# A change to a kernel

A Trainium2 kernel in raw Bass. Each change is traced through the code before it is run; then its result is given, and at the end why.

## The inputs

From the reference program:

~~~python
kernel_name = 'mk_seq_preln_d1_jaxref_r4_f90dc3'
~~~

The reference program's inputs, by name, type and shape:

~~~text
L0_attn_x: float32 [4, 1024, 256]
L0_attn_time_maa_k: float32 [1, 1, 256]
L0_attn_time_maa_v: float32 [1, 1, 256]
L0_attn_time_maa_r: float32 [1, 1, 256]
L0_attn_time_maa_g: float32 [1, 1, 256]
L0_attn_time_decay: float32 [16, 1]
L0_attn_time_faaaa: float32 [16, 1]
L0_attn_Wr: float32 [256, 256]
L0_attn_Wk: float32 [256, 256]
L0_attn_Wv: float32 [256, 256]
L0_attn_Wg: float32 [256, 256]
L0_attn_Wo: float32 [256, 256]
L0_attn_ln_w: float32 [256]
L0_attn_ln_b: float32 [256]
L0_ffn_gate_w: float32 [8, 256]
L0_ffn_w1: float32 [8, 256, 896]
L0_ffn_w2: float32 [8, 896, 256]
L0_ffn_w3: float32 [8, 256, 896]
~~~

## The kernel

This version passes the check below. Parts that the changes do not touch are left out, as marked.

~~~python
from contextlib import ExitStack
import numpy as np
import concourse.bass as bass
from concourse import mybir
F32 = mybir.dt.float32
F32R = mybir.dt.float32r
I32 = mybir.dt.int32
U32 = mybir.dt.uint32
ALU = mybir.AluOpType
ACT = mybir.ActivationFunctionType
AX_X = mybir.AxisListType.X
P = 128
B, T, C = 4, 1024, 256
NTOK = B * T
H = 16
N = C // H
KT = C // P
Q = P
TPS = 2
W = TPS * Q
STEPS = NTOK // W
SPB = T // W
HG = 4
NG = H // HG
GPS = TPS * NG
HGS = NG
# ... lines 27 to 30 left out
E = 8
F = 896
FT = F // P
CAP = T * 2 // E * 5 // 4
SLOTS = B * CAP
# ... lines 36 to 41 left out
RING = 7
ROWS = 3
# ... lines 44 to 69 left out
class At:
# ... lines 71 to 77 left out
    def count(self, per=1, more=0):
        v = per * self.const + more
        return v if self.reg is None else self.reg * per + v
    def wait(self, eng, sem, per=1, more=0):
        v = self.count(per, more)
        if self.reg is None:
            if v > 0:
                eng.wait_ge(sem, v)
        else:
            assert per * (self.least + self.const) + more > 0
            eng.wait_ge(sem, v)
            if eng in At.alone:
                eng.sem_inc(At.alone[eng], 1)
    def valid(self, n):
        return self.reg is not None or 0 <= self.const < n
class Chain:
    def __init__(self, eng, sem):
        self.eng, self.sem, self.n = eng, sem, 0
# ... lines 96 to 103 left out
    def reset(self):
        if self.n:
# ... lines 106 to 112 stand in the diff
        def tensors(ctx):
            def sb(name, shape, dt=F32):
                return ctx.enter_context(nc.sbuf_tensor(name, shape, dt))
            def ps(name, shape):
                return ctx.enter_context(nc.psum_tensor(name, shape, F32))
            return sb, ps
        sems = {}
        def sem(name):
            if name not in sems:
                sems[name] = persist.enter_context(nc.semaphore(name))
            return sems[name]
        At.alone = {nc.sync: sem("sp_waited"), nc.gpsimd: sem("pool_waited")}
        sb, _ = tensors(persist)
        kept = Kept(nc, sb)
        split = [Split(sb, 0)]
        wraw = [sb(f"wraw{k}", [P, NW]) for k in range(2)]
# ... lines 129 to 135 stand in the diff
            split.append(Split(sb2, 1))
            second = phase_b(nc, sb2, ps2, ctx, sem, ident, split, wraw, w1, w2, w3, taken, disp, out, kept)
# ... lines 138 to 184 left out
        self.w2 = sb(f"w2_{k}", [P, FT, 2, C], F32R)
# ... lines 186 to 189 left out
def raw_piece(raw, m, q):
    if m < 2:
        return raw[:, q * WPC:(q + 1) * WPC]
    return raw[:].rearrange("p (f c) -> p f c", c=C)[:, :, q * (C // WP):(q + 1) * (C // WP)]
def expert_views(w1, w3, w2):
    return [w1.rearrange("e (k p) f -> e p k f", p=P), w3.rearrange("e (k p) f -> e p k f", p=P),
            w2.rearrange("e (j p) c -> e p j c", p=P) if w2 is not None else None]
# ... lines 197 to 204 stand in the diff
    lnb_sb = sb("lnb_sb", [P, KT])
    lam_row = sb("lam_row", [P, H])
    lam_ch = sb("lam_ch", [P, KT])
    u_sb = sb("u_sb", [P, H])
# ... lines 209 to 216 left out
    ones = sb("ones", [P, P])
# ... lines 218 to 232 left out
    EH = ST // 2
# ... lines 234 to 237 left out
    var1 = sb("var1", [P, TPS])
    rstd1 = sb("rstd1", [P, TPS])
    shift1 = sb("shift1", [P, TPS])
    xn = sb("xn", [P, TPS, C])
    xT = [sb(f"xT{k}", [P, KT, W + 1]) for k in range(2)]
# ... lines 243 to 256 left out
    zg = sb("zg", [P, KT, W])
    x1 = [sb(f"x1_{k}", [P, TPS, C]) for k in range(2)]
# ... lines 259 to 261 left out
    var2 = sb("var2", [P, TPS])
# ... lines 263 to 269 stand in the diff
    lrec = sb("lrec", [P, TPS])
# ... lines 271 to 273 left out
    before = [sb(f"before{r}", [P, TPS + 1, E]) for r in range(2)]
# ... lines 275 to 277 left out
    slot_i = [sb(f"slot_i{k}", [P, TPS, 2], I32) for k in range(ROWS)]
    pX = ps("pX", [P, KT, W])
    pA = ps("pA", [P, KT, W])
# ... lines 281 to 291 stand in the diff
    x_in = [sem(f"x_in{k}") for k in range(RING)]
    maa_in, late_in, decay_in = sem("maa_in"), sem("late_in"), sem("decay_in")
# ... lines 294 to 297 left out
    xt_done, xT_ready, xcol_ready = sem("xt_done"), sem("xT_ready"), sem("xcol_ready")
# ... lines 299 to 306 left out
    attm_ready, intra_done = [[sem(f"{n}{g}") for g in range(HGS)] for n in ("attm_ready", "intra_done")]
    ysq_ready, ssum_done, yn_ready = sem("ysq_ready"), sem("ssum_done"), sem("yn_ready")
    y_ready, grlog_ready, grstd_ready = sem("y_ready"), sem("grlog_ready"), sem("grstd_ready")
# ... lines 310 to 316 stand in the diff
    taken_ready = sem("taken_ready")
# ... lines 318 to 320 left out
    turned, xh_ready, xl_ready = sem("turned"), sem("xh_ready"), sem("xl_ready")
# ... lines 322 to 328 stand in the diff
    NPIECE, PIECE0 = 3 * WP, 4
    TAIL = STEPS - 1
    def wait(eng, s, n):
        if n > 0:
            eng.wait_ge(s, n)
# ... lines 334 to 339 left out
    early_p3 = [pY[:, :, :].rearrange("p a b -> p (a b)"), early_turned[1]]
    early_cols = slice(EARLY_T.start * P, EARLY_T.stop * P)
    def on_sync(sp):
        def load_x(b):
# ... lines 344 to 356 stand in the diff
            for h in range(2):
                first = e * SLOTS + h * EH * P
                sp.dma_start(disp[first:first + EH * P, :].rearrange("(p t) c -> p (t c)", p=P),
                             empty.rearrange("p t c -> p (t c)")).then_inc(empty_out, 16)
        def first_weights(m):
            if m != 1:
                sp.wait_ge(empty_out, 16 * 2 * E)
            if m == 2:
                sp.wait_ge(wlo_ready, WP)
            sp.dma_start(wraw[m % 2][:].rearrange("p (k f) -> p k f", k=KT if m < 2 else FT),
                         first_w[m][0]).then_inc(w_in[m % 2], 16)
        for b in range(STEPS):
            sp.wait_ge(x1_ready, b + 1)
            sp.dma_start(out_view[b], x1[b % 2][:]).then_inc(x1_out[b % 2], 16)
# ... lines 371 to 374 left out
            if b == EARLY_B + 2:
                for k in range(ROWS):
                    sp.wait_ge(sent[k], SENT * len(range(k, EARLY_B + 1, ROWS)))
                sp.dma_start(kept.xtok[:, EARLY_T, :], early_rows).then_inc(rows_in, 16)
        for k in range(2):
            sp.wait_ge(x1_out[k], 16 * STEPS // 2)
    def on_gpsimd(pool):
        chain = Chain(pool, pool_chain)
# ... lines 383 to 388 left out
        chain.add(nc.gpsimd.affine_select(out=cut_off[:], in_=cut_off[:], compare_op=ALU.is_gt, fill=FAR,
                                          base=0, pattern=[[1, Q]], channel_multiplier=-1))
# ... lines 391 to 414 left out
        def norm(b, ready, mv, nmean, var, rstd, shift, used, out_ready):
            pool.wait_ge(ready, b + 1)
            pool.wait_ge(set_pool, 1)
            chain.add(nc.gpsimd.tensor_scalar(nmean[:], mv[:, :, 0], -1.0, None, ALU.mult))
            chain.link(nc.gpsimd.tensor_scalar(var[:], mv[:, :, 1], LN_EPS, None, ALU.add))
            wait(pool, used, b)
            chain.link(nc.gpsimd.tensor_tensor(rstd[:], var[:], mhalf[:, 0:TPS], ALU.pow))
# ... lines 422 to 431 stand in the diff
                wait(pool, across_done, TPS * b)
                if b == 0:
                    pool.wait_ge(set_act, 3)
                nc.gpsimd.tensor_tensor(
                    r_dec[:].rearrange("p k (t i) -> p k t i", i=Q), rT[:].rearrange("p k (t i) -> p k t i", i=Q),
                    rdecay[:].unsqueeze(2).to_broadcast([P, KT, TPS, Q]), ALU.mult).then_inc(rdec_ready, 1)
        def mixed_g(b):
            if 0 <= b < STEPS:
# ... lines 440 to 446 left out
                nc.gpsimd.tensor_tensor(mixed[3][:], mixed[3][:], xT[b % 2][:, :, 1:], ALU.add).then_inc(mixed_ready[3], 1)
        def weight_low(i):
            if 0 <= i < NPIECE:
                m, q = i // WP, i % WP
                pool.wait_ge(whi_ready, i + 1)
                nc.gpsimd.tensor_tensor(split.piece(1, m, q), raw_piece(wraw[m % 2], m, q), split.piece(0, m, q).bitcast(F32),
                                        ALU.subtract).then_inc(wlo_ready, 1)
        def scatter(b, tiles=range(TPS)):
            if 0 <= b < STEPS:
                r = b % ROWS
                if tiles[0] == 0:
                    if b == 0:
                        pool.wait_ge(empty_out, 16 * 2 * E)
                    wait(pool, sent[r], SENT * (b // ROWS))
                    pool.wait_ge(xn2_ready, b + 1)
# ... lines 462 to 464 left out
                for t in tiles:
                    for k in range(2):
                        nc.gpsimd.indirect_dma_start(
                            disp, bass.IndirectOffsetOnAxis(ap=slot_i[r][:, t, k:k + 1], axis=0),
                            row[r][:, t, :], None,
                            bounds_check=E * SLOTS - 1, oob_is_err=False).then_inc(sent[r], 16)
        def gated(b):
            if 0 <= b < STEPS:
# ... lines 473 to 478 stand in the diff
            nc.gpsimd.tensor_copy(kept.index[:, EARLY_T], kept.xtok[:, EARLY_T, ROW - 1].bitcast(I32)).then_inc(index_early, 1)
        for c in range(-3, TAIL):
# ... lines 481 to 496 left out
            chain.reset()
# ... lines 498 to 506 stand in the diff
        chain.reset()
        early_index()
        norm2(15)
        weight_low(11)
# ... lines 511 to 514 left out
    def on_scalar(act):
        for dst, src in ((lam_row, decay_row), (lam_ch, decay_ch)):
            nc.scalar.dma_start(dst[:], src).then_inc(decay_in, 16)
        act.wait_ge(decay_in, 32)
        nc.scalar.activation(lam_row[:], lam_row[:], ACT.Exp)
        nc.scalar.activation(lam_ch[:], lam_ch[:], ACT.Exp).then_inc(set_act, 1)
        def mask_table():
            act.wait_ge(set_dve, 1)
            nc.scalar.activation(dmask[:], dmask[:], ACT.Exp).then_inc(set_act, 1)
        def decay_tables():
            for k in range(KT):
                nc.scalar.activation(rdecay[:, k, :], colf[:], ACT.Exp, scale=lam_ch[:, k:k + 1])
            nc.scalar.activation(kdecay[:], lam_row[:], ACT.Exp, scale=rest[:, 0:1])
            nc.scalar.activation(sdecay[:], lam_ch[:], ACT.Exp, scale=-float(Q)).then_inc(set_act, 1)
        def normed2(b):
# ... lines 530 to 536 stand in the diff
                ins.then_inc(xn2_ready, 1)
        def receptance(b):
            if 0 <= b < STEPS:
                act.wait_ge(proj_done[0], b + 1)
                wait(act, rdec_ready, b)
                nc.scalar.copy(rT[:], pA[:]).then_inc(rT_ready, 1)
# ... lines 543 to 551 left out
        def key(b):
            if 0 <= b < STEPS:
                act.wait_ge(proj_done[1], b + 1)
# ... lines 555 to 565 stand in the diff
                    act.wait_ge(intra_done[g], TPS * (b + 1))
                wait(act, yn_ready, b)
                nc.scalar.copy(y[:], pY[:]).then_inc(y_ready, 1)
        def square_y(b):
            if 0 <= b < STEPS:
                for g in range(HGS):
                    act.wait_ge(intra_done[g], TPS * (b + 1))
                wait(act, ssum_done, b)
# ... lines 574 to 583 stand in the diff
                act.wait_ge(proj_done[2], b + 1)
                for g in range(HGS):
# ... lines 586 to 591 left out
        def normed1(b):
            if 0 <= b < STEPS:
                act.wait_ge(rstd1_ready, b + 1)
                wait(act, xt_done, b)
                for t in range(TPS):
                    ins = nc.scalar.activation(xn[:, t, :], x_ring[:, b % RING, t, :], ACT.Identity,
                                               scale=rstd1[:, t:t + 1], bias=shift1[:, t:t + 1])
                ins.then_inc(xn_ready, 1)
        def group_log(b):
            if 0 <= b < STEPS:
# ... lines 602 to 605 left out
                nc.scalar.activation(grstd[:], pX[:], ACT.Ln, scale=1.0 / N, bias=gn_eps[:, 0:1]).then_inc(grlog_ready, 1)
        def group_rstd(b):
            if 0 <= b < STEPS:
                act.wait_ge(grlog_ready, b + 1)
                nc.scalar.activation(grstd[:], grstd[:], ACT.Exp, scale=-0.5).then_inc(grstd_ready, 1)
        def weight_high(i):
            if 0 <= i < NPIECE:
                m, q = i // WP, i % WP
                act.wait_ge(w_in[m % 2], 16 * (m // 2 + 1))
                nc.scalar.copy(split.piece(0, m, q), raw_piece(wraw[m % 2], m, q)).then_inc(whi_ready, 1)
        def turned1(b):
            if 0 <= b < STEPS:
# ... lines 618 to 623 stand in the diff
                act.wait_ge(xT_ready, b + 1)
                for k in range(4):
                    wait(act, mixed_ready[k], b)
                nc.scalar.copy(xT[(b + 1) % 2][:, :, 0:1], xT[b % 2][:, :, W:W + 1]).then_inc(xcol_ready, 1)
# ... lines 628 to 632 left out
        def scaled(b):
            if 0 <= b < STEPS:
                act.wait_ge(yn_ready, b + 1)
                if b == 0:
                    act.wait_ge(late_in, 16 * NLATE)
                wait(act, zg_ready, b)
                for k in range(KT):
                    ins = nc.scalar.activation(z[:, k, :], yn[:, k, :], ACT.Identity,
                                               scale=lnw_sb[:, k:k + 1], bias=lnb_sb[:, k:k + 1])
                ins.then_inc(z_ready, 1)
        def early_hi(i):
            act.wait_ge(turned, i + 1)
            nc.scalar.copy(kept.xh[:, i, early_cols], early_turned[i]).then_inc(xh_ready, 1)
        def early_gate(f):
            act.wait_ge(h_done, f + 1)
            wait(act, hid_ready, f - 1)
            nc.scalar.activation(kept.gated[f % 2][:], early_p1[f % 2], ACT.Silu).then_inc(gated_ready, 1)
        def early_hidden_hi(f):
# ... lines 651 to 661 stand in the diff
            normed2(c - 2)
# ... lines 663 to 666 left out
            key(c + 1)
# ... lines 668 to 711 stand in the diff
    def on_vector(dve):
        chain = Chain(dve, dve_chain)
# ... lines 714 to 720 left out
        def decay_logs():
# ... lines 722 to 725 left out
            nc.vector.tensor_tensor(dmask[:], lam_row[:].unsqueeze(2).to_broadcast([P, H, Q]),
                                    lag[:].unsqueeze(1).to_broadcast([P, H, Q]), ALU.mult).then_inc(set_dve, 1)
        def center_v():
            dve.wait_ge(proj_in[2], 16)
            wv4 = WV.rearrange("p k (h n) -> p (k h) n", n=N)
# ... lines 731 to 736 stand in the diff
                                 axis=AX_X).then_inc(set_dve, 1)
# ... lines 738 to 743 left out
        def bonus(half):
            dve.wait_ge(late_in, 16 * NLATE)
# ... lines 746 to 750 left out
        def stats1(b):
            if 0 <= b < STEPS:
                dve.wait_ge(x_in[b % RING], 16 * (b // RING + 1))
# ... lines 754 to 760 left out
        def shifted(b):
            if 0 <= b < STEPS:
                xt = xT[b % 2]
                wait(dve, xcol_ready, b)
                dve.wait_ge(xT_ready, b + 1)
# ... lines 766 to 768 left out
                nc.vector.tensor_tensor(diff[:], xt[:, :, 0:W], xt[:, :, 1:], ALU.subtract).then_inc(diff_ready, 1)
# ... lines 770 to 779 left out
        def decayed_k(b):
            if 0 <= b < STEPS:
# ... lines 782 to 785 left out
                nc.vector.tensor_tensor(k_dec[:].rearrange("p t (h n) -> p t h n", n=N),
                                        p_k.rearrange("p t (h n) -> p t h n", n=N),
                                        kdecay[:].unsqueeze(1).unsqueeze(3).to_broadcast([P, TPS, H, N]),
                                        ALU.mult).then_inc(kdec_ready, 1)
        def mask(b, t, g):
            if 0 <= b < STEPS:
                dve.wait_ge(att_done, TPS * b + t + 1)
                wait(dve, intra_done[g], TPS * b + t)
                nc.vector.tensor_tensor(attm[g][:], pS[:, :, g // 2, g % 2, :], group_mask(g), ALU.mult).then_inc(attm_ready[g], 1)
        def masked_kv(b):
            if 0 <= b < STEPS:
                dve.wait_ge(kv_done, b + 1)
                wait(dve, state_ready, TPS * b)
                nc.vector.tensor_tensor(
                    kvm[:].rearrange("p t c (a n) -> p (t c) a n", a=2), p_kv.rearrange("p t c (a n) -> p (t c) a n", a=2),
                    parity[:].unsqueeze(1).unsqueeze(3).to_broadcast([P, TPS * KT, 2, N]), ALU.mult).then_inc(kvm_ready, 1)
# ... lines 802 to 810 left out
        def state_b(b):
            if 0 <= b < STEPS:
                dve.wait_ge(state_ready, TPS * b + 1)
                dve.wait_ge(across_done, TPS * b + 1)
                if b % SPB == SPB - 1:
                    nc.vector.memset(state[0][:], 0.0).then_inc(state_ready, 1)
                    return
                for k in range(KT):
                    ins = nc.vector.scalar_tensor_tensor(state[0][:, k, :], state[1][:, k, :], sdecay[:, k:k + 1], kvm[:, 1, k, :],
                                                         ALU.mult, ALU.add)
                ins.then_inc(state_ready, 1)
        def normed_y(b):
            if 0 <= b < STEPS:
                dve.wait_ge(grstd_ready, b + 1)
                dve.wait_ge(y_ready, b + 1)
                wait(dve, z_ready, b)
                nc.vector.tensor_tensor(yn[:], y[:], grstd[:], ALU.mult).then_inc(yn_ready, 1)
        def residual(b):
            if 0 <= b < STEPS:
# ... lines 830 to 836 stand in the diff
                wait(dve, rstd2_ready, b)
                for t in range(TPS):
                    chain.add(nc.vector.bn_stats(st2[:, t, :], x1[b % 2][:, t, :]))
                chain.sync()
                for t in range(TPS):
                    ins = nc.vector.bn_aggr(mv2[:, t, :], st2[:, t, :])
# ... lines 843 to 855 stand in the diff
                for t in range(TPS):
                    chain.add(nc.vector.max(two[:, t, :], prob[:, t, :]))
                chain.sync()
                chain.link(nc.vector.memset(two[:, :, 2:8], -2.0))
                for t in range(TPS):
                    chain.add(nc.vector.match_replace(mark[:, t, :], two[:, t, :], prob[:, t, :], -1.0))
                chain.sync()
                wait(dve, count_done, b - 1)
                chain.link(nc.vector.tensor_scalar(took[b % 2][:], mark[:], 0.0, None, ALU.is_lt))
        def tally(b):
            if 0 <= b < STEPS:
                r = b % 2
                last = b % SPB == SPB - 1
                chain.link(nc.vector.tensor_tensor(before[r][:, 1, :], before[r][:, 0, :], took[r][:, 0, :], ALU.add))
                following = before[r][:, 2, :] if last else before[1 - r][:, 0, :]
                wait(dve, count_done, b)
                nc.vector.tensor_tensor(following, before[r][:, 1, :], took[r][:, 1, :], ALU.add).then_inc(took_ready, 1)
                dve.wait_ge(took_ready, b + 1)
        def slots(b):
            if 0 <= b < STEPS:
# ... lines 876 to 889 left out
                wait(dve, sent[b % ROWS], SENT * (b // ROWS))
                nc.vector.tensor_copy(slot_i[b % ROWS][:], slot_top[:, :, 0:2]).then_inc(slot_ready, 1)
# ... lines 892 to 895 left out
        def early_weight():
            dve.wait_ge(rows_in, 16)
            nc.vector.tensor_scalar(kept.weight[:, EARLY_T], kept.xtok[:, EARLY_T, C], 1.0, None, ALU.mult).then_inc(weight_early, 1)
        def early_hidden(f):
            dve.wait_ge(gated_ready, f + 1)
            wait(dve, hl_ready, f - 1)
            nc.vector.tensor_tensor(kept.hid[f % 2][:], kept.gated[f % 2][:], early_p3[f % 2], ALU.mult).then_inc(hid_ready, 1)
        def early_hidden_lo(f):
            dve.wait_ge(hh_ready, f + 1)
            nc.vector.tensor_tensor(kept.hl[:, f, :], kept.hid[f % 2][:], kept.hh[:, f, :].bitcast(F32),
                                    ALU.subtract).then_inc(hl_ready, 1)
        for c in range(-3, TAIL):
# ... lines 908 to 915 left out
            mask(c, 1, 2)
# ... lines 917 to 928 stand in the diff
            decayed_k(c + 1)
            if c == -1:
                bonus(1)
            best_two(c - 2)
# ... lines 933 to 944 left out
        normed_y(14)
        mask(15, 1, 0)
# ... lines 947 to 996 stand in the diff
            for m in range(KT):
                for c in range(KT):
                    ins = nc.tensor.matmul(dst[:, m, :], w_in_sb[k][:, c, m * P:(m + 1) * P], mixed[k][:, c, :],
# ... lines 1000 to 1052 left out
        def scores(b, t):
            for c in range(KT):
                for d in range(BANDS):
                    band = slice(d * 2 * N, (d + 1) * 2 * N)
                    ins = nc.tensor.matmul(pS[:, d, c], kT[band, c, t * Q:(t + 1) * Q], r_pair[band, c, :, t * Q:(t + 1) * Q],
                                           start=True, stop=True)
# ... lines 1059 to 1065 stand in the diff
        def scores_b(b):
            if 0 <= b < STEPS:
                pe.wait_ge(attm_ready[HGS - 1], TPS * b + 1)
                scores(b, 1)
        def across(b, t):
            if 0 <= b < STEPS:
                wait(pe, state_ready, TPS * b + t)
# ... lines 1073 to 1078 stand in the diff
                        ins = nc.tensor.matmul(pY[band, c, t * Q:(t + 1) * Q], state[t][band, c, :], r_dec[band, c, t * Q:(t + 1) * Q],
                                               start=(t == 0 and c == 0), stop=False, skip_group_check=True)
                ins.then_inc(across_done, 1)
        def within(b, t, g):
            if 0 <= b < STEPS:
                c, e = g // 2, g % 2
                pe.wait_ge(attm_ready[g], TPS * b + t + 1)
# ... lines 1086 to 1090 left out
                ins.then_inc(intra_done[g], 1)
        def group_sums(b):
# ... lines 1093 to 1098 stand in the diff
                    ins = nc.tensor.matmul(pX[:, k, :], blockdiag[:], ysq[:, k, :], start=True, stop=True)
                ins.then_inc(ssum_done, 1)
        def project_o(b):
# ... lines 1102 to 1128 stand in the diff
            if 0 <= b < STEPS:
                r = b % 2
                n = TPS + (b % SPB == SPB - 1)
                pe.wait_ge(took_ready, b + 1)
                pe.wait_ge(attm_ready[HGS - 1], min(TPS * b + 8, TPS * STEPS))
                nc.tensor.matmul(pS[:, 1, 0, 0, 0:n * E], ones[:], before[r][:, 0:n, :].rearrange("p t e -> p (t e)"), start=True, stop=False)
                nc.tensor.matmul(pS[:, 1, 0, 0, 0:TPS * E], tri[:], took[r][:].rearrange("p t e -> p (t e)"),
                                 start=False, stop=True).then_inc(count_done, 1)
# ... lines 1137 to 1146 left out
        def early_up(f):
            if f == 0:
                pe.wait_ge(xl_ready, KT)
                pe.wait_ge(wlo_ready, 2 * WP)
                pe.wait_ge(attm_ready[HGS - 1], TPS * STEPS)
# ... lines 1152 to 1154 left out
            for m, dst in ((0, early_p1[f % 2]), (1, early_p3[f % 2])):
                for kt in range(KT):
                    wcut = slice(kt * F + f * P, kt * F + (f + 1) * P)
                    nc.tensor.matmul(dst, split.up[0][m][:, wcut], kept.xh[:, kt, early_cols], start=(kt == 0), stop=False)
# ... lines 1159 to 1164 stand in the diff
            turn1(c + 1)
            project_g(c)
# ... lines 1167 to 1176 left out
            within(c, 1, 1)
# ... lines 1178 to 1189 stand in the diff
                project_v(c + 1)
# ... lines 1191 to 1200 left out
        within(15, 1, 0)
# ... lines 1202 to 1226 stand in the diff
    return on_sync, on_gpsimd, on_scalar, on_vector, on_tensor
def phase_b(nc, sb, ps, ctx, sem, ident, split, wraw, w1, w2, w3, taken, disp, out, kept):
    xtok, xh, xl, gated, hid = kept.xtok, kept.xh, kept.xl, kept.gated, kept.hid
# ... lines 1230 to 1235 left out
    p1, p3, py, pt = [[banks_in_order[f"{n}{k}"] for k in range(2)] for n in ("p1_", "p3_", "py", "pt")]
# ... lines 1237 to 1244 left out
    sent = [sem(f"sent{k}") for k in range(ROWS)]
# ... lines 1246 to 1249 left out
    TB = 2 * NCH - 1
# ... lines 1251 to 1286 left out
    def bank_of(i, n):
        _, ks, ts = BANKS[i]
        w = len(ts) * P
        src = pt[n % 2][:, 0:len(ks) * w].rearrange("p (k s) -> p k s", k=len(ks))
# ... lines 1291 to 1297 left out
    def on_sync(sp):
# ... lines 1299 to 1305 left out
        def load_weights(e, m):
# ... lines 1307 to 1309 left out
            dst = wraw[k][:].rearrange("p (k f) -> p k f", k=KT if m < 2 else FT)
# ... lines 1311 to 1323 left out
    def on_gpsimd(pool):
# ... lines 1325 to 1350 left out
        def first(e):
# ... lines 1352 to 1382 left out
    def on_scalar(act):
# ... lines 1384 to 1391 left out
        def turn_hi(e, i):
            u = e.const % 2
            src, cut = bank_of(i, TB * u + i)
# ... lines 1395 to 1474 left out
        def first(e):
# ... lines 1476 to 1509 left out
    def on_vector(dve):
        def turn_lo(e, i):
            src, cut = bank_of(i, TB * (e.const % 2) + i)
            e.wait(dve, xh_ready, TB, i + 1)
            nc.vector.tensor_tensor(xl[cut], src, xh[cut].bitcast(F32), ALU.subtract).then_inc(xl_ready, 1)
        def keep_weight(e):
# ... lines 1516 to 1519 left out
            src = xtok[:, :, col] if e.reg is None else xtok[:, :, bass.ds(col, 1)].squeeze(2)
# ... lines 1521 to 1587 left out
        def first(e):
# ... lines 1589 to 1620 left out
    def on_tensor(pe):
        def turn(e, i):
# ... lines 1623 to 1626 left out
            src, _ = bank_of(i, n)
# ... lines 1628 to 1649 left out
        def down(e, t, taken_with=None, skipped=0):
# ... lines 1651 to 1659 left out
            w2, to = split[e.const % 2].w2, py[j % 2]
# ... lines 1661 to 1698 left out
        def first(e):
# ... lines 1700 to 1759 left out
def kernel(**inputs):
# ... lines 1761 to 1765 left out
    att = "L0_attn_"
    arrays = {
        "x": a[att + "x"].reshape(NTOK, C),
        "maa": np.stack([by_channel(a[att + "time_maa_" + k]) for k in "rkvg"], axis=1),
        "decay_row": np.broadcast_to(a[att + "time_decay"].reshape(1, H), (P, H)),
# ... lines 1771 to 1777 stand in the diff
    }
# ... lines 1779 to 1785 left out
~~~

## The check

Each version is built for the chip and then run in the instruction-level simulator with its race detector on. The run must end, and the outputs must be finite and agree with the reference within bounds. A version can fail by a data race, a semaphore race, a deadlock, NaN or inf, wrong values, a read of memory that it has not written, or a refusal by the build. The simulator fills memory that was never written with NaN and refuses most reads of bytes that still belong to an earlier tile.

## Change 1, to the kernel above

~~~diff
--- before.py
+++ after.py
@@ -106,7 +106,7 @@
             self.sync()
             self.eng.sem_inc(self.sem, -self.n)
             self.n = 0
-def build(nc, x, maa, decay_row, decay_ch, u_row, wrT, wkT, wvT, wgT, woT, lnw, lnb, gateT, w1, w2, w3, out):
+def build(nc, x, maa, decay_row, decay_ch, u_row, wrT, wkT, wvT, wgT, woT, wo, lnw, lnb, gateT, w1, w2, w3, out):
     disp = nc.dram_tensor("disp", [E * SLOTS, ROW], F32).ap()
     persist = ExitStack()
     with persist:
@@ -129,7 +129,7 @@
         ident = sb("ident", [P, P])
         taken = sb("taken", [P, E], I32)
         with ExitStack() as ctx:
-            first = phase_a(nc, *tensors(ctx), ctx, sem, ident, x, maa, decay_row, decay_ch, u_row, (wrT, wkT, wvT, wgT, woT),
+            first = phase_a(nc, *tensors(ctx), ctx, sem, ident, x, maa, decay_row, decay_ch, u_row, (wrT, wkT, wvT, wgT, woT, wo),
                             lnw, lnb, gateT, disp, out, split[0], wraw, expert_views(w1, w3, w2), taken, kept)
         with ExitStack() as ctx:
             sb2, ps2 = tensors(ctx)
@@ -197,8 +197,8 @@
 def phase_a(nc, sb, ps, ctx, sem, ident, x, maa, decay_row, decay_ch, u_row, weights, lnw, lnb, gateT, disp, out,
             split, wraw, first_w, taken, kept):
     x_ring = sb("x_ring", [P, RING, TPS, C])
-    w_in_sb = [t[:] for t in kept.w_in_sb] + [sb("w_in_sb4", [P, KT, C])[:]]
-    WV, WO = w_in_sb[2], w_in_sb[4]
+    w_in_sb = [t[:] for t in kept.w_in_sb]
+    WV, WO = w_in_sb[2], sb("w_o", [P, KT, C + E])
     gate_sb = sb("gate_sb", [P, KT, E])
     maa_sb = sb("maa_sb", [P, 4, KT])
     lnw_sb = sb("lnw_sb", [P, KT])
@@ -263,7 +263,10 @@
     rstd2 = sb("rstd2", [P, TPS])
     shift2 = sb("shift2", [P, TPS])
     row = [sb(f"row{k}", [P, TPS, ROW]) for k in range(ROWS)]
-    x2T = sb("x2T", [P, KT, W])
+    std_all = sb("std_all", [P, STEPS, TPS])
+    xg = [sb(f"xg{k}", [P, TPS, E]) for k in range(2)]
+    logit = sb("logit", [P, TPS, E])
+    nbias = sb("nbias", [P, TPS])
     nlmax = sb("nlmax", [P, TPS])
     lexp = sb("lexp", [P, TPS, E])
     lsum = sb("lsum", [P, TPS])
@@ -281,11 +284,12 @@
     pB = ps("pB", [P, KT, W])
     pY = ps("pY", [P, KT, W])
     pS = ps("pS", [P, BANDS, KT, 2, Q])
-    pX_tok = pX[:, :, :].rearrange("p a b -> p (a b)").rearrange("p (t c) -> p t c", t=TPS)
+    p_o = [pX[:, :, :].rearrange("p a b -> p (a b)")[:, 0:C + E], pS[:, 2].rearrange("p k e i -> p (k e i)")[:, 0:C + E]]
+    p_gsum = pY[:, 0, 0:E]
+    p_fold = pY[:, 1, 0:KT * E].rearrange("p (k e) -> p k e", e=E)
     p_logit = pS[:, 0, 0, 0, 0:TPS * E].rearrange("p (t e) -> p t e", t=TPS)
     p_count = pS[:, 1, 0, 0, 0:TPS * E].rearrange("p (t e) -> p t e", t=TPS)
     p_total = pS[:, 1, 0, 0, TPS * E:(TPS + 1) * E]
-    p_x2 = pS[:, 2].rearrange("p k e i -> p k (e i)")
     p_k = pS[:, 3].rearrange("p t e i -> p t (e i)")
     pA_tok = pA[:, :, :].rearrange("p a b -> p (a b)").rearrange("p (t c) -> p t c", t=TPS)
     p_kv = pA[:, 0, 0:TPS * KT * 2 * N].rearrange("p (t c n) -> p t c n", t=TPS, c=KT)
@@ -310,7 +314,9 @@
     z_ready, zg_ready, wo_done = sem("z_ready"), sem("zg_ready"), sem("wo_done")
     x1_ready, stat2_ready, rstd2_ready = sem("x1_ready"), sem("stat2_ready"), sem("rstd2_ready")
     x1_out = [sem(f"x1_out{k}") for k in range(2)]
-    xn2_ready, x2t_done, x2T_ready = sem("xn2_ready"), sem("x2t_done"), sem("x2T_ready")
+    xn2_ready, std_ready, xg_ready = sem("xn2_ready"), sem("std_ready"), sem("xg_ready")
+    gate_in, wo_in, gate_summed, gate_ready = sem("gate_in"), sem("wo_in"), sem("gate_summed"), sem("gate_ready")
+    fold_done, fold_ready, sum_ready, bias_ready = sem("fold_done"), sem("fold_ready"), sem("sum_ready"), sem("bias_ready")
     logit_done, lmax_ready, lexp_ready, took_ready = sem("logit_done"), sem("lmax_ready"), sem("lexp_ready"), sem("took_ready")
     count_done, slot_ready, sent = sem("count_done"), sem("slot_ready"), [sem(f"sent{k}") for k in range(ROWS)]
     dve_chain, pool_chain = sem("dve_chain"), sem("pool_chain")
@@ -322,7 +328,7 @@
     h_done, gated_ready, hid_ready = sem("h_done"), sem("gated_ready"), sem("hid_ready")
     hh_ready, hl_ready = sem("hh_ready"), sem("hl_ready")
     weight_early, index_early = sem("weight_early"), sem("index_early")
-    NLATE = 1 + 4
+    NLATE = 1 + 3
     SENT = 16 * TPS * 2
     x_view = x.rearrange("(s t p) c -> s p t c", t=TPS, p=P)
     out_view = out[0:NTOK, :].rearrange("(s t p) c -> s p t c", t=TPS, p=P)
@@ -344,13 +350,16 @@
             sp.dma_start(x_ring[:, b % RING], x_view[b]).then_inc(x_in[b % RING], 16)
         load_x(0)
         sp.dma_start(maa_sb[:], maa).then_inc(maa_in, 16)
+        sp.dma_start(gate_sb[:], gateT.rearrange("(k p) e -> p k e", p=P)).then_inc(gate_in, 16)
         for k in range(4):
             sp.dma_start(w_in_sb[k], weights[k].rearrange("(k p) c -> p k c", p=P)).then_inc(proj_in[k], 16)
         load_x(1)
-        sp.dma_start(WO, weights[4].rearrange("(k p) c -> p k c", p=P)).then_inc(late_in, 16)
-        for dst, src in ((gate_sb, gateT.rearrange("(k p) e -> p k e", p=P)), (lnw_sb, lnw), (lnb_sb, lnb), (u_sb, u_row)):
+        sp.dma_start(WO[:, :, 0:C], weights[4].rearrange("(k p) c -> p k c", p=P)).then_inc(late_in, 16)
+        for dst, src in ((lnw_sb, lnw), (lnb_sb, lnb), (u_sb, u_row)):
             sp.dma_start(dst[:], src).then_inc(late_in, 16)
-        for b in range(2, RING):
+        load_x(2)
+        sp.dma_start(zg[:], weights[5].rearrange("(k p) c -> p k c", p=P)).then_inc(wo_in, 16)
+        for b in range(3, RING):
             load_x(b)
         sp.wait_ge(set_pool, 3)
         for e in range(E):
@@ -422,10 +431,15 @@
             nc.gpsimd.tensor_tensor(shift[:], nmean[:], rstd[:], ALU.mult).then_inc(out_ready, 1)
         def norm1(b):
             if 0 <= b < STEPS:
+                wait(pool, std_ready, b)
                 norm(b, stat1_ready, mv1, nmean1, var1, rstd1, shift1, xn_ready, rstd1_ready)
+                nc.gpsimd.tensor_tensor(std_all[:, b, :], var1[:], rstd1[:], ALU.mult).then_inc(std_ready, 1)
         def norm2(b):
             if 0 <= b < STEPS:
+                wait(pool, lexp_ready, b)
                 norm(b, stat2_ready, mv2, nmean2, var2, rstd2, shift2, xn2_ready, rstd2_ready)
+                pool.wait_ge(lmax_ready, b + 1)
+                nc.gpsimd.tensor_tensor(nbias[:], nlmax[:], rstd2[:], ALU.mult).then_inc(bias_ready, 1)
         def decayed_r(b):
             if 0 <= b < STEPS:
                 pool.wait_ge(rT_ready, b + 1)
@@ -473,6 +487,8 @@
                 pool.wait_ge(z_ready, b + 1)
                 pool.wait_ge(gT_ready, b + 1)
                 wait(pool, wo_done, b)
+                if b == 0:
+                    pool.wait_ge(fold_done, 1)
                 nc.gpsimd.tensor_tensor(zg[:], z[:], gT[b % 2][:], ALU.mult).then_inc(zg_ready, 1)
         def early_index():
             pool.wait_ge(rows_in, 16)
@@ -498,9 +514,9 @@
         norm2(13)
         gated(14)
         weight_low(10)
+        weight_low(9)
         scatter(12)
         chain.reset()
-        weight_low(9)
         norm2(14)
         gated(15)
         scatter(13)
@@ -530,7 +546,6 @@
             if 0 <= b < STEPS:
                 act.wait_ge(rstd2_ready, b + 1)
                 wait(act, sent[b % ROWS], SENT * (b // ROWS))
-                wait(act, x2t_done, b - 1)
                 for t in range(TPS):
                     ins = nc.scalar.activation(row[b % ROWS][:, t, 0:C], x1[b % 2][:, t, :], ACT.Identity,
                                                scale=rstd2[:, t:t + 1], bias=shift2[:, t:t + 1])
@@ -555,11 +570,15 @@
                 wait(act, att_done, TPS * b)
                 wait(act, kt_done, b)
                 nc.scalar.copy(kT[:], pB[:]).then_inc(kT_ready, 1)
-        def turned2(b):
-            if 0 <= b < STEPS:
-                act.wait_ge(x2t_done, b + 1)
-                wait(act, logit_done, b)
-                nc.scalar.copy(x2T[:], p_x2).then_inc(x2T_ready, 1)
+        def folded():
+            act.wait_ge(fold_done, 1)
+            act.wait_ge(late_in, 16 * NLATE)
+            nc.scalar.copy(WO[:, :, C:C + E], p_fold).then_inc(fold_ready, 1)
+        def keep_logits(b):
+            if 0 <= b < STEPS:
+                act.wait_ge(logit_done, b + 1)
+                wait(act, sum_ready, b - 1)
+                nc.scalar.copy(xg[b % 2][:], p_logit).then_inc(xg_ready, 1)
         def keep_y(b):
             if 0 <= b < STEPS:
                 for g in range(HGS):
@@ -574,10 +593,11 @@
                 nc.scalar.activation(ysq[:], pY[:], ACT.Square).then_inc(ysq_ready, 1)
         def logit_exp(b):
             if 0 <= b < STEPS:
-                act.wait_ge(lmax_ready, b + 1)
+                act.wait_ge(bias_ready, b + 1)
+                act.wait_ge(sum_ready, b + 1)
                 wait(act, took_ready, b)
                 for t in range(TPS):
-                    ins = nc.scalar.activation(lexp[:, t, :], p_logit[:, t, :], ACT.Exp, bias=nlmax[:, t:t + 1])
+                    ins = nc.scalar.activation(lexp[:, t, :], logit[:, t, :], ACT.Exp, scale=rstd2[:, t:t + 1], bias=nbias[:, t:t + 1])
                 ins.then_inc(lexp_ready, 1)
         def value(b):
             if 0 <= b < STEPS:
@@ -618,6 +638,7 @@
                 act.wait_ge(xt_done, b + 1)
                 for k in range(4):
                     wait(act, mixed_ready[k], b - 1)
+                wait(act, logit_done, b - 1)
                 nc.scalar.copy(xT[b % 2][:, :, 1:], pX[:]).then_inc(xT_ready, 1)
         def column(b):
             if 0 <= b < STEPS:
@@ -651,11 +672,13 @@
             act.wait_ge(hid_ready, f + 1)
             nc.scalar.copy(kept.hh[:, f, :], kept.hid[f % 2][:]).then_inc(hh_ready, 1)
         for c in range(-2, TAIL):
-            logit_exp(c - 3)
             group_log(c - 1)
             value(c)
+            if c == 0:
+                folded()
             turned1(c + 1)
             group_rstd(c - 1)
+            logit_exp(c - 2)
             gate(c)
             normed1(c + 2)
             scaled(c - 1)
@@ -668,44 +691,40 @@
             if c == -1:
                 decay_tables()
             square_y(c)
-            turned2(c - 2)
             weight_high(c - 4)
             keep_y(c)
             column(c + 1)
-        logit_exp(12)
+            keep_logits(c + 1)
         group_log(14)
         value(15)
         group_rstd(14)
+        scaled(14)
+        logit_exp(13)
         normed2(13)
-        scaled(14)
         gate(15)
+        square_y(15)
         keep_y(15)
-        square_y(15)
-        turned2(13)
         early_hi(0)
         early_hi(1)
         group_log(15)
-        logit_exp(13)
+        group_rstd(15)
+        scaled(15)
+        logit_exp(14)
         early_gate(0)
-        group_rstd(15)
-        normed2(14)
-        scaled(15)
         early_gate(1)
         early_hidden_hi(0)
-        turned2(14)
+        normed2(14)
+        early_hidden_hi(1)
         early_gate(2)
         weight_high(11)
-        early_hidden_hi(1)
-        logit_exp(14)
+        early_hidden_hi(2)
         early_gate(3)
-        normed2(15)
-        early_hidden_hi(2)
-        turned2(15)
         early_hidden_hi(3)
         logit_exp(15)
         early_gate(4)
+        normed2(15)
+        early_hidden_hi(4)
         early_gate(5)
-        early_hidden_hi(4)
         early_hidden_hi(5)
         early_gate(6)
         early_hidden_hi(6)
@@ -731,6 +750,11 @@
             chain.link(nc.vector.reduce_sum(vmean[:], wv4, axis=AX_X))
             chain.link(nc.vector.tensor_scalar(vmean[:], vmean[:], 1.0 / N, None, ALU.mult))
             nc.vector.tensor_tensor(wv4, wv4, vmean[:].unsqueeze(2).to_broadcast([P, KT * H, N]), ALU.subtract).then_inc(set_dve, 1)
+        def center_gate():
+            dve.wait_ge(gate_summed, 1)
+            for k in range(KT):
+                ins = nc.vector.scalar_tensor_tensor(gate_sb[:, k, :], p_gsum, -1.0 / C, gate_sb[:, k, :], ALU.mult, ALU.add)
+            ins.then_inc(gate_ready, 1)
         def head_parity():
             dve.wait_ge(set_pool, 2)
             nc.vector.reduce_sum(parity[:], blockdiag[:].rearrange("p (m a n) -> p a m n", a=2, n=N)[:, :, :, 0],
@@ -830,7 +854,18 @@
                 dve.wait_ge(wo_done, b + 1)
                 wait(dve, x1_out[b % 2], 16 * (b // 2))
                 wait(dve, xn2_ready, b - 1)
-                nc.vector.tensor_tensor(x1[b % 2][:], x_ring[:, b % RING], pX_tok, ALU.add).then_inc(x1_ready, 1)
+                for t in range(TPS):
+                    ins = nc.vector.tensor_tensor(x1[b % 2][:, t, :], x_ring[:, b % RING, t, :], p_o[t][:, 0:C], ALU.add)
+                ins.then_inc(x1_ready, 1)
+        def logit_sum(b):
+            if 0 <= b < STEPS:
+                dve.wait_ge(xg_ready, b + 1)
+                dve.wait_ge(std_ready, b + 1)
+                wait(dve, lexp_ready, b)
+                for t in range(TPS):
+                    ins = nc.vector.scalar_tensor_tensor(logit[:, t, :], xg[b % 2][:, t, :], std_all[:, b, t:t + 1], p_o[t][:, C:C + E],
+                                                         ALU.mult, ALU.add)
+                ins.then_inc(sum_ready, 1)
         def stats2(b):
             if 0 <= b < STEPS:
                 dve.wait_ge(x1_ready, b + 1)
@@ -843,13 +878,14 @@
                 ins.then_inc(stat2_ready, 1)
         def logit_max(b):
             if 0 <= b < STEPS:
-                dve.wait_ge(logit_done, b + 1)
-                wait(dve, lexp_ready, b)
-                nc.vector.reduce_max(nlmax[:], p_logit, axis=AX_X, negate=True).then_inc(lmax_ready, 1)
+                dve.wait_ge(sum_ready, b + 1)
+                wait(dve, bias_ready, b)
+                nc.vector.reduce_max(nlmax[:], logit[:], axis=AX_X, negate=True).then_inc(lmax_ready, 1)
         def best_two(b):
             if 0 <= b < STEPS:
                 prob = row[b % ROWS][:, :, C:C + E]
                 dve.wait_ge(lexp_ready, b + 1)
+                wait(dve, sent[b % ROWS], SENT * (b // ROWS))
                 chain.link(nc.vector.reduce_sum(lsum[:], lexp[:], axis=AX_X))
                 chain.link(nc.vector.reciprocal(lrec[:], lsum[:]))
                 chain.link(nc.vector.tensor_tensor(prob, lexp[:], lrec[:].unsqueeze(2).to_broadcast([P, TPS, E]), ALU.mult))
@@ -917,12 +953,15 @@
             mask(c, 1, 3)
             state_b(c)
             stats1(c + 3)
+            if c == -3:
+                center_gate()
             mixing(c + 1, 2)
             if c == -1:
                 center_v()
             residual(c - 1)
+            logit_sum(c - 1)
             slots(c - 3)
-            logit_max(c - 2)
+            logit_max(c - 1)
             stats2(c - 1)
             if c == -1:
                 bonus(0)
@@ -947,50 +986,64 @@
         mask(15, 1, 1)
         mask(15, 1, 2)
         mask(15, 1, 3)
+        best_two(13)
+        tally(13)
         slots(12)
         chain.reset()
         residual(14)
+        logit_sum(14)
         early_lo(0)
-        logit_max(13)
         early_lo(1)
+        logit_max(14)
         stats2(14)
-        best_two(13)
-        tally(13)
-        early_hidden(0)
-        normed_y(15)
         slots(13)
         chain.reset()
-        early_hidden_lo(0)
-        early_hidden(1)
-        early_weight()
-        residual(15)
-        logit_max(14)
-        early_hidden(2)
-        stats2(15)
+        normed_y(15)
         best_two(14)
         tally(14)
+        early_hidden(0)
+        residual(15)
+        logit_sum(15)
+        early_hidden(1)
+        logit_max(15)
+        stats2(15)
+        chain.reset()
+        early_hidden_lo(0)
         early_hidden_lo(1)
+        early_hidden(2)
         slots(14)
         chain.reset()
+        early_weight()
+        early_hidden_lo(2)
         early_hidden(3)
-        state_b(15)
-        logit_max(15)
-        early_hidden_lo(2)
+        early_hidden_lo(3)
         best_two(15)
         tally(15)
         early_hidden(4)
+        early_hidden_lo(4)
         slots(15)
         chain.reset()
-        early_hidden_lo(3)
         early_hidden(5)
-        early_hidden_lo(4)
+        early_hidden_lo(5)
         early_hidden(6)
-        early_hidden_lo(5)
         early_hidden_lo(6)
         nc.vector.tensor_tensor(taken[:], base[:], base0[:], ALU.subtract).then_inc(taken_ready, 1)
         dve.wait_ge(taken_ready, 1)
     def on_tensor(pe):
         pe.wait_ge(set_pool, 1)
+        def gate_sums():
+            pe.wait_ge(gate_in, 16)
+            for k in range(KT):
+                ins = nc.tensor.matmul(p_gsum, ones[:], gate_sb[:, k, :], start=(k == 0), stop=(k == KT - 1))
+            ins.then_inc(gate_summed, 1)
+        def fold():
+            pe.wait_ge(wo_in, 16)
+            pe.wait_ge(gate_ready, 1)
+            for m in range(KT):
+                for k in range(KT):
+                    ins = nc.tensor.matmul(p_fold[:, m, :], zg[:, k, m * P:(m + 1) * P], gate_sb[:, k, :],
+                                           start=(k == 0), stop=(k == KT - 1))
+            ins.then_inc(fold_done, 1)
         def project(b, k, dst):
             if b == 0:
                 pe.wait_ge(proj_in[k], 16)
@@ -1059,7 +1112,8 @@
             ins.then_inc(att_done, 1)
         def scores_a(b):
             if 0 <= b < STEPS:
-                wait(pe, lexp_ready, b - 2)
+                wait(pe, xg_ready, b + 1)
+                wait(pe, sum_ready, b - 1)
                 wait(pe, slot_ready, b - 3)
                 pe.wait_ge(kdec_ready, b + 1)
                 scores(b, 0)
@@ -1073,6 +1127,8 @@
                 if t == 0:
                     pe.wait_ge(rdec_ready, b + 1)
                     wait(pe, y_ready, b)
+                    if b == 0:
+                        pe.wait_ge(fold_ready, 1)
                 for c in range(KT):
                     for d in range(BANDS):
                         band = slice(d * 2 * N, (d + 1) * 2 * N)
@@ -1093,6 +1149,7 @@
             if 0 <= b < STEPS:
                 pe.wait_ge(ysq_ready, b + 1)
                 wait(pe, x1_ready, b)
+                wait(pe, sum_ready, b)
                 if b == 0:
                     pe.wait_ge(set_pool, 2)
                 for k in range(KT):
@@ -1102,27 +1159,22 @@
             if 0 <= b < STEPS:
                 pe.wait_ge(zg_ready, b + 1)
                 pe.wait_ge(xT_ready, min(b + 3, STEPS))
-                if b == 0:
-                    pe.wait_ge(late_in, 16 * NLATE)
+                pe.wait_ge(attm_ready[HGS - 1], min(TPS * b + 4, TPS * STEPS))
                 for t in range(TPS):
                     for c in range(KT):
-                        ins = nc.tensor.matmul(pX_tok[:, t, :], zg[:, c, t * Q:(t + 1) * Q], WO[:, c, :],
+                        ins = nc.tensor.matmul(p_o[t], zg[:, c, t * Q:(t + 1) * Q], WO[:, c, :],
                                                start=(c == 0), stop=(c == KT - 1))
                 ins.then_inc(wo_done, 1)
-        def turn2(b):
-            if 0 <= b < STEPS:
-                pe.wait_ge(xn2_ready, b + 1)
-                pe.wait_ge(attm_ready[HGS - 1], min(TPS * b + 6, TPS * STEPS))
+        def logits(b):
+            if 0 <= b < STEPS:
+                pe.wait_ge(xT_ready, b + 1)
+                wait(pe, attm_ready[HGS - 1], TPS * b)
+                wait(pe, xg_ready, b)
+                if b == 0:
+                    pe.wait_ge(gate_ready, 1)
                 for t in range(TPS):
                     for c in range(KT):
-                        ins = nc.tensor.transpose(p_x2[:, c, t * Q:(t + 1) * Q], row[b % ROWS][:, t, c * P:(c + 1) * P], ident[:])
-                ins.then_inc(x2t_done, 1)
-        def logits(b):
-            if 0 <= b < STEPS:
-                pe.wait_ge(x2T_ready, b + 1)
-                for t in range(TPS):
-                    for c in range(KT):
-                        ins = nc.tensor.matmul(p_logit[:, t, :], x2T[:, c, t * Q:(t + 1) * Q], gate_sb[:, c, :],
+                        ins = nc.tensor.matmul(p_logit[:, t, :], xT[b % 2][:, c, 1 + t * Q:1 + (t + 1) * Q], gate_sb[:, c, :],
                                                start=(c == 0), stop=(c == KT - 1))
                 ins.then_inc(logit_done, 1)
         def count(b):
@@ -1159,6 +1211,7 @@
                     nc.tensor.matmul(dst, split.up[0][m][:, wcut], kept.xl[:, kt, early_cols], start=False, stop=False)
                     ins = nc.tensor.matmul(dst, split.up[1][m][:, wcut], kept.xh[:, kt, early_cols], start=False, stop=(kt == KT - 1))
             ins.then_inc(h_done, 1)
+        gate_sums()
         for c in range(-1, TAIL):
             scores_a(c)
             across(c, 0)
@@ -1178,12 +1231,12 @@
             within(c, 1, 2)
             within(c, 1, 3)
             count(c - 3)
-            turn2(c - 2)
             project_o(c - 1)
-            logits(c - 2)
+            logits(c + 1)
             if c == -1:
                 project_v(0)
                 turn_k(0)
+                fold()
             else:
                 turn_k(c + 1)
                 group_sums(c)
@@ -1202,25 +1255,19 @@
         within(15, 1, 1)
         within(15, 1, 2)
         count(12)
-        turn2(13)
         within(15, 1, 3)
         project_o(14)
         early_turn(0)
         early_turn(1)
-        logits(13)
         group_sums(15)
+        count(13)
         early_up(0)
         early_up(1)
-        count(13)
+        project_o(15)
         early_up(2)
-        turn2(14)
-        project_o(15)
-        logits(14)
+        count(14)
         early_up(3)
         early_up(4)
-        count(14)
-        turn2(15)
-        logits(15)
         early_up(5)
         count(15)
         early_up(6)
@@ -1771,7 +1818,7 @@
         "decay_ch": by_channel(np.repeat(a[att + "time_decay"].reshape(H), N)),
         "u_row": np.broadcast_to(a[att + "time_faaaa"].reshape(1, H), (P, H)),
         "wrT": a[att + "Wr"].T, "wkT": a[att + "Wk"].T, "wvT": a[att + "Wv"].T,
-        "wgT": a[att + "Wg"].T, "woT": a[att + "Wo"].T,
+        "wgT": a[att + "Wg"].T, "woT": a[att + "Wo"].T, "wo": a[att + "Wo"],
         "lnw": by_channel(a[att + "ln_w"]), "lnb": by_channel(a[att + "ln_b"]),
         "gateT": a["L0_ffn_gate_w"].T,
         "w1": a["L0_ffn_w1"], "w2": a["L0_ffn_w2"], "w3": a["L0_ffn_w3"],
~~~

### Trace

**1. Hunks in order.**
- build/phase_a: extra weight `wo`. `WO` becomes `w_o` [P,2,264].
- Tiles: `x2T` (2048 bytes per partition) goes. `std_all`, `xg`, `logit`, `nbias` come.
- PSUM: `pX_tok` and `p_x2` go. `p_o[0]` is bank pX, `p_o[1]` is bank `pS[:,2]`; `p_gsum` and `p_fold` lie in pY.
- Semaphores: `x2t_done`, `x2T_ready` go, ten names come. `NLATE` goes from 5 to 4.
- Sync: `gate_sb` early on `gate_in`, `wo` into `zg` on `wo_in`.
- Pool: `std_all`, `nbias`, a `fold_done` wait in `gated(0)`, `weight_low(9)` earlier.
- ACT: `turned2` goes; `folded` and `keep_logits` come; `logit_exp` has new operands and runs one trip earlier; tail reordered.
- DVE: `center_gate`, `logit_sum`, split `residual`, earlier `logit_max`, a `sent` wait in `best_two`, tail reordered, `state_b(15)` dropped.
- PE: `gate_sums`, `fold`, `logits` from `xT`, 264-column `project_o`; `turn2` goes.
- Host: `"wo"` without transpose.

**2. Is the algebra the same?** The centred gate G has zero column sums, because `p_gsum` times `-1.0 / C` is added. `xn` is (x-mean)·rstd1. `std_all` is (var+eps)·(var+eps)^-0.5, so `xg`·std = x·G. `fold` puts zg[out, in chunk m] as stationary against gate[out], giving in-channel rows m, stored at `WO[:, :, C:C+E]`. `p_o` columns 256..263 are then attention·G. The sum is x1·G, and scale `rstd2` with bias -max·rstd2 gives the softmax exponent. The order of rounding moves only slightly, and the shapes agree.

**3. Operands and space.** 264 fp32 columns are 1056 bytes, inside one 2 KiB bank. `logit_sum` and `center_gate` each have one PSUM tensor input, and `logit_sum` adds a [P,1] SBUF scalar. Pool touches only SBUF in the new lines. The SBUF change is negative. The fold's second `start=True` clears bits, not the finished m=0 data.

**4. Startup.** Late DMAs are WO, lnw, lnb, u: four, equal to `NLATE`. `folded` waits 64. `gate_sums` needs `ones`, whose writer is left out; only `pe.wait_ge(set_pool, 1)` stands before it. DVE trip -3 meets `gate_summed`, which PE issues before its loop, so no cycle. PE trip -1 runs `logits(0)` and then `fold()`, with `wo_in` filled by unblocked DMAs. ACT trip 0 copies the fold, and `across(0,0)` waits `fold_ready` before rewriting pY. `gated(0)` rewrites `zg` after `fold_done`. The p_gsum read by DVE is closed for PE by `gate_ready`.

**5. Bank 0, p_logit.** At c=5 `logits(6)` waits `attm_ready[3]` >= 12, which is `mask(5,1,3)`, and `xg_ready` >= 6. `scores_a(6)` waits `xg_ready` >= 7, so ACT has read. For `xT[0]`, `turned1(8)` waits `logit_done` >= 7, so `logits(6)` has finished. Column 0 written by `column` is not read by `logits`.

**6. Bank 2 and pX.** `project_o(4)` in trip 5 waits `attm_ready[3]` >= 12 (masks of 5 done) and `xT_ready` >= 7 (pX emptied by `turned1(6)`). `group_sums(5)` waits `x1_ready` and `sum_ready` >= 5, so both DVE readers of pX are through. `scores_a(6)` waits `sum_ready` >= 5 before bank 2 is rewritten. Ordered.

**7. Small buffers.** `logit`: `logit_sum(b)` waits `lexp_ready` >= b. `nlmax`: `logit_max` waits `bias_ready` >= b. `rstd2`, `nbias`: `norm2(b)` waits `lexp_ready` >= b. `var1`: `wait(pool, std_ready, b)`. `xg[b%2]`: `keep_logits` waits `sum_ready` >= b-1. `prob` can now be written before `normed2`, and its own `sent` wait covers the old scatter.

**8. Steady-state cycle?** In trip c, `logit_exp(c-2)` needs `bias_ready` c-1, that is `norm2(c-2)`. That needs `lmax_ready` c-1 and `stat2_ready` c-1, both from DVE trip c-1, and `lexp_ready` c-2 from ACT trip c-1. `logit_sum(c-1)` in DVE trip c needs only that exponent. On ACT, `normed1(c+2)` and `scaled(c-1)` now follow `logit_exp(c-2)`. Could Pool stand in `norm1(c+3)` or `gated(c-1)` ahead of `norm2(c-2)`? The Pool loop body is left out; the printed tail has `norm2(13)` before `gated(14)`. No printed line shows a cycle, but the `norm1` place stays unseen.

**9. Tail, DVE against PE.** `best_two(13)` and `tally(13)` now precede `slots(12)`. Can `count(13)` overwrite `p_count` before `slots(12)` reads it? `took_ready` 14 alone would allow it. However PE issues `group_sums(15)` first, which waits `x1_ready` >= 15 from `residual(14)`, placed after `slots(12)` and its `chain.reset()`. Closed. `took` and `before` are two deep: `best_two(13)` writes `took[1]`; `tally(13)` waits `count_done` >= 13 before writing `before[0]`. `mark` and `two` are single, and `best_two(13)` rewrites them before `slots(12)`. The body of `slots` is left out, so whether it reads `mark` is not shown.

**10. Tail, waits in turn.** `count(12)` needs `attm_ready[3]` 32, before `best_two(13)` on DVE; `tally(13)` then gets its 13. `logit_exp(13)` gets `norm2(13)`. `project_o(14)` gets `gated(14)`, then `residual(14)`, `logit_sum(14)`, `logit_max(14)` and `norm2(14)` run. `group_sums(15)` gives `group_rstd(15)`; `count(13)` gives `slots(13)`, `normed_y(15)`, `scaled(15)`, `gated(15)`, `project_o(15)`. `logit_exp(14)` needs `took_ready` 14 and `bias_ready` 15: present. `best_two(14)` and `early_hidden(0)` follow `early_gate(0)`. `early_hidden_lo(1)` needs hi(1), after `normed2(14)`: available. `slots(14)` needs `count(14)` after `early_up(2)`. `early_hidden(3)` and `early_hidden_lo(3)` precede `logit_exp(15)`; that needs `norm2(15)`, fed by `lmax_ready` 16. `best_two(15)` needs `sent[0]` 320, meaning `scatter(12)`. No cycle.

**11. pY after the square/keep swap.** `keep_y(15)` now follows `square_y(15)`. `early_up(0)` writes `early_p3[0]`, which is pY. It waits `xl_ready` KT=2, hence `early_hi(1)`, which ACT issues after `keep_y(15)`; ScalarE is strict FIFO as the Trainium skill's TensorE page says. Whether lines 1152 to 1154 wait on `y_ready` is unseen, but this chain stands.

**12. Dropped `state_b(15)`.** It zeroed `state[0]` at a batch end; no `across(16)` reads it, and no printed wait asks for its increment. `weight_low(9)` before `scatter(12)` needs only `whi_ready` 10, reached in ACT's loop.

**13. Weighing.** No fault follows from the printed lines. The riskiest new access is `count(13)` into `p_count` against the late `slots(12)`, closed by `wait(pe, x1_ready, b)` in `group_sums(15)`. Unseen risks remain in order: `slots` reading `mark` (wrong values), the Pool loop order (deadlock), the write of `ones` (race). The forecast is a pass.

Verdict before the run: it passes the check (chance of passing: 73 in 100).

### Result

The version passed the check. It also gave the right result on a Trainium2 chip.

## Why change 1 passed

A near version failed with a data race:

~~~text
RaceCondition: Single-core race (core 0)
WRITE(row1) without proper synchronization with prior op READ(row1) that updates sent1 to 224, but this WRITE only waited on sent1 >= 192. The prior op is SDMA packets on SWDGE queue 0 (qPoolDynamic) engines 0,1,2,3,4,5,6,7,8,9,10,11,12,13,14,15 (#41 on engine 0).
Prior Instruction I-1033 :  PL DMACopy out=[dt.float32@disp_set:[[265, 10240], [1, 265]]] in=[dt.float32@row1_set:[[530, 128], [1, 265]], dt.int32@slot_i1_set+1:[[4, 128], [1, 1]], R[Pool_val_10239_1031]] queue=qPoolDynamic mode=Copy oob_is_err=False cce_op=AluOpType.bypass single_packet=False ant_dge_precooked=False  update:S[sent1]+=16
[cut]
~~~

From that version to this one:

~~~diff
--- before.py
+++ after.py
@@ -886,4 +886,5 @@
                 prob = row[b % ROWS][:, :, C:C + E]
                 dve.wait_ge(lexp_ready, b + 1)
+                wait(dve, sent[b % ROWS], SENT * (b // ROWS))
                 chain.link(nc.vector.reduce_sum(lsum[:], lexp[:], axis=AX_X))
                 chain.link(nc.vector.reciprocal(lrec[:], lsum[:]))
~~~

The place that could most easily have broken is the probability write in `best_two`, which stores to `row[b % ROWS][:, :, C:C + E]` while an older scatter may still read that row. In the starting kernel `normed2(b)` waited `sent`. `turn2(b)` waited `xn2_ready`, and `turned2`, `logits`, `logit_max` and `logit_exp` followed, so `lexp_ready` implied that the row was free. The change takes logits from `xT` and runs `logit_exp(b)` before `normed2(b)`, so `lexp_ready` no longer carries that order. The added `wait(dve, sent[b % ROWS], SENT * (b // ROWS))` restores it.

The near version lacks exactly that line. `SENT` is 64. The message has a read of `row1` that brings `sent1` to 224 = 192 + 32, the second of the four copies of `scatter(10)`; `slot_i1_set+1` agrees with t=0, k=1. The write had waited only for 192, the count `normed2(10)` asks. The cut message does not print the writer; likely it is `best_two(13)`, whose new wait asks 64·4 = 256. The rule comes from the message, and the Trainium skill's DMA page agrees: a wait for a completion semaphore's full count orders a DMA against the waiting engine's later work.

The trace in hindsight. The forecast was right. Step 7 decided it: "its own `sent` wait covers the old scatter". Step 13 ranked another access as riskiest.

- Step 8, "needs only that exponent", is false: `logit_sum(c-1)` also waits `xg_ready` and `std_ready` >= c.
- Step 10, "`best_two(14)` and `early_hidden(0)` follow `early_gate(0)`", is false for `best_two(14)`: it needs `logit_exp(14)`, which ACT issues before `early_gate(0)`.
- Step 10, "`early_hidden_lo(3)` precede `logit_exp(15)`", is false: no wait of `logit_exp(15)` needs it.

Steps 4, 8, 9 and 11 left the writer of `ones`, the Pool loop order, `slots` reading `mark`, and the unseen lines of `early_up` open. The pass and the correct chip result settle these for the runs made.

To carry over. When a change removes a stage or moves a consumer ahead of it, list the waits that the stage carried for other instructions, and check that each writer of a buffer read by an in-flight DMA is still ordered after that DMA, for instance by its own wait for the DMA's full semaphore count or through a chain of waits such as `lexp_ready` carried in the starting kernel.
